# A change to a kernel

A Trainium2 kernel in Tile for eight cores. Each change is traced through the code before it is run; then its result is given, and at the end why.

## The inputs

From the reference program:

~~~python
kernel_name = 'mk_seq_preln_d1_jaxref_r8_d156d5'
~~~

The reference program's inputs, by name, type and shape, before any split over the cores:

~~~text
L0_attn_x: bfloat16 [8, 256, 128]
L0_attn_WQ: bfloat16 [1024, 128]
L0_attn_bQ: bfloat16 [1024]
L0_attn_WK: bfloat16 [1024, 128]
L0_attn_bK: bfloat16 [1024]
L0_attn_WV: bfloat16 [1024, 128]
L0_attn_bV: bfloat16 [1024]
L0_attn_WO: bfloat16 [128, 1024]
L0_attn_bO: bfloat16 [128]
L0_attn_Wg: bfloat16 [1024, 128]
L0_attn_bg: bfloat16 [1024]
L0_attn_alpha_logit: bfloat16 [16, 64]
L0_attn_ln_gamma: bfloat16 [128]
L0_attn_ln_beta: bfloat16 [128]
L0_ffn_W1: bfloat16 [8, 512, 128]
L0_ffn_W2: bfloat16 [8, 128, 512]
L0_ffn_Wr: bfloat16 [8, 128]
~~~

## The kernel

This version passes the check below.

~~~python
import concourse.bass as bass
from concourse import mybir
from concourse.masks import make_identity
BF = mybir.dt.bfloat16
F32 = mybir.dt.float32
I32 = mybir.dt.int32
AF = mybir.ActivationFunctionType
OP = mybir.AluOpType
CORES = ("core_a", "core_b", "hbm")
EPS = 1e-5
NT = 8
NG = 4
E, F = 8, 512
def input_shard_spec():
    return {"L0_attn_x": (CORES, None, None)}
def kernel(tc, ins, outs):
    nc = tc.nc
    with tc.sbuf_pool(name="sb", bufs=1) as sb, tc.psum_pool(name="ps", bufs=1) as ps:
        with tc.manual_schedule():
            body(tc, nc, ins, outs, sb, ps)
def body(tc, nc, ins, outs, sb, ps):
    V, S, G, P = nc.vector, nc.scalar, nc.gpsimd, nc.tensor
    out = outs[0]
    def tile(shape, dt, name):
        return sb.tile(shape, dt, name=name)
    def pproj(name, shape=(128, 2, 256), dt=F32):
        return ps.tile(list(shape), dt, name=name, tag="proj", bufs=4)
    x_sb = tile([128, 2, 128], BF, "x_sb")
    pk1 = tile([8, 128], BF, "pk1")
    pk2 = tile([2, 128], BF, "pk2")
    bias = tile([128, 1024], BF, "bias")
    wr = tile([8, 128], BF, "wr")
    bvb = tile([128, 1024], BF, "bvb")
    bob = tile([128, 128], BF, "bob")
    wT = {n: tile([128, 1, 1024], BF, n + "T") for n in ("WQ", "WK", "WV", "Wg")}
    woT = tile([128, 8, 128], BF, "woT")
    w1T = tile([128, 1, E * F], BF, "w1T")
    w2T = tile([128, 4, E * 128], BF, "w2T")
    def row(n):
        return ins[n].rearrange("(o c) -> o c", o=1)
    nc.sync.dma_start(out=x_sb[:], in_=ins["L0_attn_x"][0].rearrange("(j p) d -> p j d", p=128))
    nc.scalar.preload_act_table_set("natural_log_exp_and_others")
    nc.scalar.dma_start(out=pk1[:], in_=ins["L0_attn_alpha_logit"].rearrange("h i -> (h i)").rearrange("(n p) -> n p", p=128))
    nc.scalar.dma_start(out=pk2[0:1, :], in_=row("L0_attn_ln_gamma"))
    nc.scalar.dma_start(out=pk2[1:2, :], in_=row("L0_attn_ln_beta"))
    for n in ("WQ", "WK", "WV", "Wg"):
        nc.sync.dma_start_transpose(out=wT[n][:], in_=ins["L0_attn_" + n][:, :])
        if n == "WK":
            nc.sync.dma_start(out=bvb[:], in_=row("L0_attn_bV").to_broadcast([128, 1024]))
    nc.sync.dma_start(out=bob[:], in_=row("L0_attn_bO").to_broadcast([128, 128]))
    nc.sync.dma_start(out=wr[:], in_=ins["L0_ffn_Wr"][:, :])
    nc.sync.dma_start_transpose(out=woT[:], in_=ins["L0_attn_WO"][:, :])
    nc.sync.dma_start_transpose(out=w1T[:], in_=ins["L0_ffn_W1"].rearrange("e f d -> (e f) d"))
    nc.sync.dma_start_transpose(out=w2T[:], in_=ins["L0_ffn_W2"].rearrange("e d f -> (e d) f"))
    def causal(a, pattern):
        G.affine_select(out=a, in_=a, pattern=pattern, compare_op=OP.is_ge, fill=0.0, base=0, channel_multiplier=-1)
    def zero(eng, ap):
        eng.memset(ap.bitcast(F32), 0.0)
    KS = [tile([128, 4, 1152], BF, f"KS{i}") for i in range(2)]
    KL = tile([128, NT, 2, 128], BF, "KL")
    warm = tile([128, 512], BF, "warm")
    zero(V, bias[:])
    zero(V, warm[:])
    vb = tile([128, 1], F32, "vb")
    V.memset(vb[:], EPS * EPS)
    mhalf = tile([128, 2], F32, "mhalf")
    V.memset(mhalf[:], -0.5)
    zero(V, KS[0][:, 0:2, :].rearrange("p a b -> p (a b)"))
    S.copy(KL[:, :, :, 64:128], warm[:, 0:64].unsqueeze(1).unsqueeze(1).to_broadcast([128, NT, 2, 64]))
    ident = tile([128, 128], BF, "ident")
    make_identity(nc, ident[:])
    G.dma_start(out=bias[0:1, :], in_=row("L0_attn_bQ"))
    G.dma_start(out=bias[64:65, :], in_=row("L0_attn_bK"))
    G.dma_start(out=bias[32:33, :], in_=row("L0_attn_bg"))
    iot = tile([128, 73], F32, "iot")
    io8 = tile([128, 8], F32, "io8")
    G.iota(iot[:], pattern=[[-1, 73]], base=8, channel_multiplier=0, allow_small_or_imprecise_dtypes=True)
    zero(G, KS[0][:, 2:4, :].rearrange("p a b -> p (a b)"))
    mask = tile([128, 128], BF, "mask")
    G.memset(mask[:], 1.0)
    causal(mask[:], [[1, 128]])
    wps = ps.tile([128, 512], F32, name="wps", tag="S", bufs=2)
    def keep_warm(n):
        for _ in range(n):
            P.matmul(wps[:], warm[:, 0:128], warm[:], start=True, stop=True)
    keep_warm(3)
    st = tile([128, 2, 6], F32, "st")
    mv = tile([128, 2, 2], F32, "mv")
    lnv = tile([128, 2], F32, "lnv")
    rr = tile([128, 2, 2], F32, "rr")
    xn = tile([128, 2, 128], BF, "xn")
    gbf = tile([128, 2], F32, "gbf")
    lgf = tile([128, 8], F32, "lgf")
    nla = tile([128, 8], F32, "nla")
    xnT = tile([128, 256], BF, "xnT")
    wrT = tile([128, 8], BF, "wrT")
    arg = tile([128, NT, 73], F32, "arg")
    Et = tile([128, NT, 74], BF, "Et")
    Ft = tile([128, NT, 72], BF, "Ft")
    def args(eng, lo, hi):
        n = hi - lo
        eng.tensor_tensor(out=arg[:, lo:hi], in0=nla[:, lo:hi].unsqueeze(2).to_broadcast([128, n, 73]),
                          in1=iot[:].unsqueeze(1).to_broadcast([128, n, 73]), op=OP.mult)
    def exps(lo, hi):
        S.activation(Et[:, lo:hi, 0:73], arg[:, lo:hi], AF.Exp)
    def flip(eng, lo, hi):
        eng.tensor_copy(Ft[:, lo:hi, :], Et[:, lo:hi, 1:73][:, :, ::-1])
    sc = tile([128, 2, 2], F32, "sc")
    v1 = tile([128, 2], F32, "v1")
    def rstd(j):
        S.activation(lnv[:, j:j + 1], mv[:, j, 1:2], AF.Ln, scale=1.0 + EPS, bias=vb[:])
        S.activation(rr[:, 0, j:j + 1], lnv[:, j:j + 1], AF.Exp, scale=-0.5)
    pT = ps.tile([128, 256], BF, name="pT", tag="S", bufs=2)
    def normal(j):
        V.tensor_scalar(out=xn[:, j, :], in0=x_sb[:, j, :], scalar1=mv[:, j, 0:1], scalar2=rr[:, 0, j:j + 1],
                        op0=OP.subtract, op1=OP.mult)
        P.transpose(pT[:, j * 128:(j + 1) * 128], xn[:, j, :], ident[:])
    def affine(j):
        c = slice(j * 128, (j + 1) * 128)
        V.tensor_scalar(out=xnT[:, c], in0=pT[:, c], scalar1=gbf[:, 0:1], scalar2=gbf[:, 1:2], op0=OP.mult, op1=OP.add)
    for j in range(2):
        V.bn_stats(out=st[:, j, :], in_=x_sb[:, j, :])
        V.bn_aggr(out=mv[:, j, :], in_=st[:, j, :])
    V.tensor_scalar(out=v1[:], in0=mv[:, :, 1], scalar1=EPS, scalar2=None, op0=OP.add)
    rstd(0)
    pk1T = pproj("pk1T", (128, 8), BF)
    P.transpose(pk1T[:], pk1[:], ident[0:8, 0:8])
    keep_warm(2)
    V.tensor_scalar_max(lgf[:], pk1T[:], -9.7)
    S.activation(nla[:], lgf[:], AF.Exp, scale=-1.0)
    S.activation(nla[:], nla[:], AF.Ln, bias=1.0)
    pk2T = pproj("pk2T", (128, 2), BF)
    P.transpose(pk2T[:], pk2[:], ident[0:2, 0:2])
    normal(0)
    V.tensor_copy(gbf[:], pk2T[:])
    args(V, 0, 4)
    args(G, 4, 8)
    G.tensor_tensor(out=rr[:, 1, :], in0=v1[:], in1=mhalf[:], op=OP.pow)
    rstd(1)
    exps(0, 4)
    exps(4, 8)
    base = tile([128, 2, 128], F32, "base")
    xl = tile([128, 2, 128], F32, "xl")
    Qr = tile([128, NT, 256], BF, "Qr")
    Kr = tile([128, NT, 256], BF, "Kr")
    Gt = tile([128, NT, 256], BF, "Gt")
    Vt = tile([128, 2, 1024], BF, "Vt")
    QA = tile([128, NT, 128], BF, "QA")
    KA = tile([128, NT, 128], BF, "KA")
    QD = tile([128, NT, 256], BF, "QD")
    QL = tile([128, NT, 2, 64], BF, "QL")
    OG = tile([128, NT, 256], BF, "OG")
    AA = tile([128, 3, NT, 2, 128], BF, "AA")
    zero(G, AA[:, 0, 4:8, 1, :])
    x1 = tile([128, 2, 128], F32, "x1")
    def residual():
        for j in range(2):
            G.tensor_scalar(out=xl[:, j, :], in0=x_sb[:, j, :], scalar1=sc[:, 0, j:j + 1], scalar2=sc[:, 1, j:j + 1],
                            op0=OP.mult, op1=OP.add)
    def residual2():
        G.tensor_tensor(out=base[:], in0=xl[:], in1=bob[:].unsqueeze(1).to_broadcast([128, 2, 128]), op=OP.add)
    def tl(c):
        return slice(4 * c, 4 * c + 4)
    def tk(b):
        return slice(128 * b, 128 * b + 128)
    def copy(eng, dst, src):
        (S.copy if eng is S else V.tensor_copy)(dst, src)
    def bmm(o, rows, i, k, start):
        P.matmul(o, bias[rows, k * 128:(k + 1) * 128], ident[rows, i:i + 1].to_broadcast([rows.stop - rows.start, 128]),
                 start=start, stop=False, skip_group_check=True)
    def wmm(o, n, k, b):
        P.matmul(o, wT[n][:, 0, k * 128:(k + 1) * 128], xnT[:, tk(b)], start=False, stop=True, skip_group_check=True)
    def qkb(b, c, split=False):
        pq, pk = pproj("pq", (128, 4, 128)), pproj("pk", (128, 4, 128))
        full, top, bottom = slice(0, 128), slice(0, 64), slice(64, 128)
        for u in range(4):
            bmm(pq[:, u, :], top if split else full, 0, 4 * c + u, u == 0)
            bmm(pk[:, u, :], bottom if split else full, 64, 4 * c + u, u == 0)
        return pq, pk
    def qkw(b, c, t):
        for n, t in zip(("WQ", "WK"), t):
            for u in range(4):
                wmm(t[:, u, :], n, 4 * c + u, b)
    def qe(b, c, t, eng=S):
        copy(eng, Qr[:, tl(c), tk(b)], t[0][:])
    def ke(b, c, t, eng=S):
        copy(eng, Kr[:, tl(c), tk(b)], t[1][:])
    def vproj(b, c):
        pv = pproj("pv", (128, 512))
        o = slice(512 * c, 512 * c + 512)
        P.matmul(pv[:], xnT[:, tk(b)], wT["WV"][:, 0, o], start=True, stop=True)
        return lambda: V.tensor_tensor(out=Vt[:, b, o], in0=pv[:], in1=bvb[:, o], op=OP.add)
    def gproj(b, c):
        pg = pproj("pg", (128, 4, 128))
        for u in range(4):
            bmm(pg[:, u, :], slice(0, 128), 32, 4 * c + u, u == 0)
        for u in range(4):
            wmm(pg[:, u, :], "Wg", 4 * c + u, b)
        return lambda: S.activation(Gt[:, tl(c), tk(b)], pg[:], AF.Silu)
    def off(half, j):
        return 512 * half + 128 * j
    def tab(t, c, lo, n, blocks=None):
        v = t[:, tl(c), lo:lo + n]
        return v if blocks is None else v.unsqueeze(2).to_broadcast([128, 4, blocks, n])
    def decayD(b, c):
        a = tl(c)
        V.tensor_tensor(out=QD[:, a, tk(b)].rearrange("p a (b t) -> p a b t", t=16),
                        in0=Qr[:, a, tk(b)].rearrange("p a (b t) -> p a b t", t=16), in1=tab(Et, c, 0, 16, 8), op=OP.mult)
    def decayS(b, c, js=range(4)):
        a, i = tl(c), (2 * b + c) % 2
        k = Kr[:, a, tk(b)].rearrange("p a (h t) -> p a h t", h=2)
        ks = KS[i][:].rearrange("p a (q c) -> p a q c", q=2)
        for j in js:
            n = 16 * (j + 1)
            V.tensor_tensor(out=ks[:, :, :, 128 * j:128 * j + n], in0=k[:, :, :, 0:n], in1=tab(Ft, c, 56 - 16 * j, n, 2), op=OP.mult)
    def decayQL(eng, b, c):
        a = tl(c)
        eng.tensor_tensor(out=QL[:, a, b], in0=Qr[:, a, 128 * b + 64:128 * b + 128], in1=tab(Et, c, 8, 64), op=OP.mult)
    def decayKL(eng, b, c):
        a = tl(c)
        eng.tensor_tensor(out=KL[:, a, b, 0:64], in0=Kr[:, a, 128 * b:128 * b + 64], in1=tab(Ft, c, 0, 64), op=OP.mult)
    def decayK(c):
        a = tl(c)
        G.tensor_tensor(out=KA[:, a, 64:128], in0=Kr[:, a, 64:128], in1=tab(Ft, c, 0, 64), op=OP.mult)
        G.tensor_tensor(out=KA[:, a, 0:64], in0=KL[:, a, 0, 0:64], in1=Et[:, a, 72:73].to_broadcast([128, 4, 64]), op=OP.mult)
    def decayQ0(c):
        a = tl(c)
        G.tensor_tensor(out=QA[:, a, 0:64], in0=Qr[:, a, 128:192], in1=tab(Et, c, 8, 64), op=OP.mult)
    def decayQ1(c):
        a = tl(c)
        G.tensor_tensor(out=QA[:, a, 64:128], in0=QL[:, a, 1], in1=Et[:, a, 72:73].to_broadcast([128, 4, 64]), op=OP.mult)
    def score_tile():
        return ps.tile([128, 2, 512], F32, name="A", tag="S", bufs=2)
    def evac(A, i, c):
        S.copy(AA[:, i, tl(c)].rearrange("p u h t -> p h u t"), A[:].rearrange("p h (u t) -> p h u t", u=4))
    def half(A, h):
        return A[:, h].rearrange("p (u t) -> p u t", u=4)
    def evac_act(A, i, c, h):
        S.copy(AA[:, i, tl(c), h, :], half(A, h))
    def evac_dve(A, i, c, h):
        V.copy_predicated(AA[:, i, tl(c), h, :], mask[:].bitcast(mybir.dt.uint16).unsqueeze(1).to_broadcast([128, 4, 128]), half(A, h))
    def diag(b, c, h):
        causal(AA[:, b, tl(c), h, :], [[0, 4], [1, 128]])
    def scores(b, c, warmup=0):
        A = score_tile()
        for _ in range(warmup):
            P.matmul(A[:, 0, :], warm[:, 0:128], warm[:], start=True, stop=True, skip_group_check=True)
        i = (2 * b + c) % 2
        def mm(u, hh, lhs, rhs, o, n, start):
            r = slice(64 * hh, 64 * hh + 64)
            P.matmul(A[:, hh, u * 128 + o:u * 128 + o + n], lhs(r), rhs(r), start=start, stop=True, skip_group_check=True)
        for u in range(4):
            p = 4 * c + u
            for half in range(2):
                if half:
                    for hh in range(2):
                        mm(u, hh, lambda r: KL[r, p, b, :], lambda r: QL[r, p, b, :], 64, 64, True)
                for j in range(4):
                    o, t0 = off(half, j), 64 * half + 16 * j
                    for hh in range(2):
                        mm(u, hh, lambda r: KS[i][r, u, o:o + 128], lambda r: QD[r, p, b * 128 + t0:b * 128 + t0 + 16], t0, 16, half == 0)
        return A
    def cross(c):
        A = [pproj("X", (128, 512)) for _ in range(2)]
        for u in range(4):
            for hh in range(2):
                r = slice(64 * hh, 64 * hh + 64)
                P.matmul(A[hh][:, u * 128:u * 128 + 128], KA[r, 4 * c + u, :], QA[r, 4 * c + u, :], start=True, stop=True, skip_group_check=True)
        return [lambda eng, h=h: copy(eng, AA[:, 2, tl(c), h, :], A[h][:].rearrange("p (u t) -> p u t", u=4)) for h in range(2)]
    def av(b, c):
        O = pproj("O", (128, 4, 128))
        for u in range(4):
            p = 4 * c + u
            for s in range(b, -1, -1):
                for hh in range(2):
                    h = 2 * p + hh
                    P.matmul(O[64 * hh:64 * hh + 64, u, :], Vt[:, s, 64 * h:64 * h + 64], AA[:, 2 * b if s < b else b, p, hh, :],
                             start=s == b, stop=s == 0, skip_group_check=True)
        return lambda: V.tensor_tensor(out=OG[:, tl(c), tk(b)], in0=O[:], in1=Gt[:, tl(c), tk(b)], op=OP.mult)
    st2 = tile([128, 2, 6], F32, "st2")
    mv2 = tile([128, 2, 2], F32, "mv2")
    ve = tile([128, 2], F32, "ve")
    r2 = tile([128, 2], F32, "r2")
    xn2 = tile([128, 2, 128], BF, "xn2")
    x2T = tile([128, 256], BF, "x2T")
    lgt = tile([128, 2, 8], F32, "lgt")
    m8 = tile([128, 2, 8], F32, "m8")
    i8 = tile([128, 2, 8], mybir.dt.uint32, "i8")
    i8f = tile([128, 2, 8], F32, "i8f")
    w12 = tile([128, 2, 2], F32, "w12")
    dl = tile([128, 2], F32, "dl")
    gate = tile([128, 2, 8], F32, "gate")
    g2 = tile([128, 2, 8], F32, "g2")
    hT = tile([128, 2, E, 4, 128], BF, "hT")
    mine = tile([128, 2, 128], BF, "mine")
    xo = tile([128, 2, 128], F32, "xo")
    def wo(j):
        y = pproj("y", (128, 128))
        for p in range(NT):
            P.matmul(y[:], OG[:, p, j * 128:(j + 1) * 128], woT[:, p, :], start=p == 0, stop=p == NT - 1)
        def power():
            V.tensor_scalar(out=ve[:, j:j + 1], in0=mv2[:, j, 1:2], scalar1=EPS, scalar2=None, op0=OP.add)
            G.tensor_tensor(out=r2[:, j:j + 1], in0=ve[:, j:j + 1], in1=mhalf[:, 0:1], op=OP.pow)
        return (lambda: V.tensor_tensor(out=x1[:, j, :], in0=y[:], in1=base[:, j, :], op=OP.add),
                lambda: V.bn_stats(out=st2[:, j, :], in_=x1[:, j, :]),
                lambda: V.bn_aggr(out=mv2[:, j, :], in_=st2[:, j, :]),
                power)
    def ln2(j):
        V.tensor_scalar(out=xn2[:, j, :], in0=x1[:, j, :], scalar1=mv2[:, j, 0:1], scalar2=r2[:, j:j + 1],
                        op0=OP.subtract, op1=OP.mult)
    def ln2t(j):
        pT = pproj("pT2", (128, 128), BF)
        P.transpose(pT[:], xn2[:, j, :], ident[:])
        V.tensor_copy(x2T[:, j * 128:(j + 1) * 128], pT[:])
    def router(j):
        pl = pproj("pl", (128, 8))
        P.matmul(pl[:], x2T[:, j * 128:(j + 1) * 128], wrT[:], start=True, stop=True)
        V.max(out=m8[:, j, :], in_=pl[:])
        V.max_index(out=i8[:, j, :], in_max=m8[:, j, :], in_values=pl[:])
        V.tensor_tensor(out=dl[:, j:j + 1], in0=m8[:, j, 0:1], in1=m8[:, j, 1:2], op=OP.subtract)
        V.tensor_copy(i8f[:, j, :], i8[:, j, :])
        S.activation(dl[:, j:j + 1], dl[:, j:j + 1], AF.Tanh, scale=0.5)
    def gates(j):
        V.tensor_scalar(out=w12[:, j, 0:1], in0=dl[:, j:j + 1], scalar1=0.5, scalar2=0.5, op0=OP.mult, op1=OP.add)
        V.tensor_scalar(out=w12[:, j, 1:2], in0=dl[:, j:j + 1], scalar1=-0.5, scalar2=0.5, op0=OP.mult, op1=OP.add)
        V.tensor_scalar(out=gate[:, j, :], in0=io8[:], scalar1=i8f[:, j, 0:1], scalar2=w12[:, j, 0:1], op0=OP.is_equal, op1=OP.mult)
        V.tensor_scalar(out=g2[:, j, :], in0=io8[:], scalar1=i8f[:, j, 1:2], scalar2=w12[:, j, 1:2], op0=OP.is_equal, op1=OP.mult)
        V.tensor_tensor(out=gate[:, j, :], in0=gate[:, j, :], in1=g2[:, j, :], op=OP.add)
    def ffn1(j, q):
        def mm(ph, e):
            for k in range(4):
                P.matmul(ph[:, k, :], w1T[:, 0, e * F + k * 128:e * F + (k + 1) * 128], x2T[:, j * 128:(j + 1) * 128], start=True, stop=True)
        if (j, q) == (1, 3):
            for u in range(2):
                ph = ps.tile([128, 4, 128], F32, name="phl", tag="S", bufs=2) if u == 0 else pproj("phl", (128, 4, 128))
                mm(ph, 2 * q + u)
                S.activation(hT[:, j, 2 * q + u], ph[:], AF.Silu)
            return
        ph = ps.tile([128, 2, 4, 128], F32, name="ph", tag="S", bufs=2)
        for u in range(2):
            mm(ph[:, u], 2 * q + u)
        S.activation(hT[:, j, 2 * q:2 * q + 2], ph[:], AF.Silu)
    pys = {}
    def ffn2(j, q, defer=False):
        last = (j, q) == (1, 3)
        py = None if last else pproj("py", (128, 2, 128))
        for u in range(2):
            e = 2 * q + u
            o = pproj("pyl", (128, 128)) if last else py[:, u, :]
            for k in range(4):
                P.matmul(o[:] if last else o, hT[:, j, e, k, :], w2T[:, k, e * 128:(e + 1) * 128], start=k == 0, stop=k == 3)
            pys[j, e] = o[:] if last else o
        if not defer:
            combine(j, q)
    def combine(j, q):
        for u in range(2):
            e = 2 * q + u
            g = gate[:, j, e:e + 1]
            if e == 1:
                V.tensor_scalar(out=xo[:, j, :], in0=pys[j, e], scalar1=g, scalar2=None, op0=OP.mult)
                continue
            if e == E - 1:
                V.tensor_tensor(out=x1[:, j, :], in0=x1[:, j, :], in1=xo[:, j, :], op=OP.add)
            acc = xo if u and e < E - 1 else x1
            V.scalar_tensor_tensor(out=(mine if e == E - 1 else acc)[:, j, :], in0=pys[j, e], scalar=g, in1=acc[:, j, :],
                                   op0=OP.mult, op1=OP.add)
    every = tile([64, 2, 8, 2, 128], BF, "every")
    def exchange(j):
        with tc.collective(replica_groups=[list(range(8))], shared_outs=[every[:, j]], sems=1) as cc:
            (recv,) = cc.sems
            inc = cc.remote_dma_broadcast_einops(every[:, j], mine[:, j, :], remote_sem=recv, repeat="R (q s) f -> S q R s f", sizes={"s": 2})
            cc.wait_inc(recv, inc, acquire=[every[:, j]])
        nc.sync.dma_start(out=out[:, j * 128:(j + 1) * 128, :].rearrange("r (q s) d -> q r (s d)", s=2), in_=every[:, j].rearrange("q r s d -> q r (s d)"))
    def routerw():
        G.iota(io8[:], pattern=[[1, 8]], base=0, channel_multiplier=0, allow_small_or_imprecise_dtypes=True)
    def routerw2():
        wrp = pproj("wrp", (128, 8), BF)
        P.transpose(wrp[:], wr[:], ident[0:8, 0:8])
        V.tensor_copy(wrT[:], wrp[:])
    t00 = qkb(0, 0)
    affine(0)
    flip(V, 0, 4)
    qkw(0, 0, t00)
    qe(0, 0, t00)
    ke(0, 0, t00)
    normal(1)
    flip(V, 4, 8)
    affine(1)
    V.tensor_scalar(out=sc[:, 0, :], in0=rr[:, 1, :], scalar1=1.0, scalar2=None, op0=OP.add)
    V.scalar_tensor_tensor(out=sc[:, 1, :], in0=mv[:, :, 0], scalar=-1.0, in1=rr[:, 1, :], op0=OP.mult, op1=OP.mult)
    t01 = qkb(0, 1)
    qkw(0, 1, t01)
    zero(G, KS[1][:].rearrange("p a b -> p (a b)"))
    zero(G, AA[:, 1, 4:8, 1, :])
    decayD(0, 0)
    decayQL(V, 0, 0)
    decayKL(V, 0, 0)
    decayS(0, 0)
    qe(0, 1, t01)
    ke(0, 1, t01)
    residual()
    S.preload_act_table_set("silu_and_others")
    v00 = vproj(0, 0)
    v01 = vproj(0, 1)
    a00 = scores(0, 0, 3)
    decayD(0, 1)
    decayQL(G, 0, 1)
    decayKL(G, 0, 1)
    decayS(0, 1)
    v00()
    routerw()
    routerw2()
    g00 = gproj(0, 0)
    evac_act(a00, 0, 0, 0)
    evac_act(a00, 0, 0, 1)
    diag(0, 0, 0)
    diag(0, 0, 1)
    v01()
    g00()
    a01 = scores(0, 1, 1)
    evac_act(a01, 0, 1, 0)
    diag(0, 1, 0)
    evac_dve(a01, 0, 1, 1)
    g01 = gproj(0, 1)
    g01()
    t10 = qkb(1, 0)
    qkw(1, 0, t10)
    o00 = av(0, 0)
    o00()
    residual2()
    qe(1, 0, t10)
    ke(1, 0, t10)
    o01 = av(0, 1)
    o01()
    y0 = wo(0)
    t11 = qkb(1, 1)
    qkw(1, 1, t11)
    decayK(0)
    decayQ0(0)
    decayD(1, 0)
    decayQL(V, 1, 0)
    y0[0]()
    decayS(1, 0, (0, 1))
    y0[1]()
    decayKL(V, 1, 0)
    y0[2]()
    decayS(1, 0, (2,))
    decayQ1(0)
    y0[3]()
    decayK(1)
    decayS(1, 0, (3,))
    qe(1, 1, t11)
    ke(1, 1, t11)
    g10 = gproj(1, 0)
    g10()
    a10 = scores(1, 0)
    evac_act(a10, 1, 0, 0)
    evac_act(a10, 1, 0, 1)
    diag(1, 0, 0)
    diag(1, 0, 1)
    ln2(0)
    decayD(1, 1)
    decayQL(V, 1, 1)
    ln2t(0)
    decayQ0(1)
    decayQ1(1)
    decayKL(V, 1, 1)
    decayS(1, 1)
    c0 = cross(0)
    c0[0](S)
    c0[1](S)
    ffn1(0, 0)
    v10 = vproj(1, 0)
    v10()
    v11 = vproj(1, 1)
    a11 = scores(1, 1)
    evac_act(a11, 1, 1, 0)
    diag(1, 1, 0)
    evac_dve(a11, 1, 1, 1)
    v11()
    g11 = gproj(1, 1)
    g11()
    o10 = av(1, 0)
    ffn1(0, 1)
    o10()
    c1 = cross(1)
    c1[0](S)
    c1[1](V)
    router(0)
    ffn1(0, 2)
    gates(0)
    ffn2(0, 0, defer=True)
    o11 = av(1, 1)
    o11()
    combine(0, 0)
    y1 = wo(1)
    for f in y1:
        f()
    ffn2(0, 1)
    ffn1(0, 3)
    ln2(1)
    ffn2(0, 2)
    ln2t(1)
    ffn1(1, 0)
    router(1)
    ffn2(0, 3)
    exchange(0)
    ffn1(1, 1)
    gates(1)
    ffn2(1, 0)
    ffn1(1, 2)
    ffn2(1, 1)
    ffn1(1, 3)
    ffn2(1, 2)
    ffn2(1, 3)
    exchange(1)
~~~

## The check

Each version is built for the chip and then run in the instruction-level simulator with its race detector on. The run must end, and the outputs must be finite and agree with the reference within bounds. A version can fail by a data race, a semaphore race, a deadlock, NaN or inf, wrong values, a read of memory that it has not written, or a refusal by the build. The simulator fills memory that was never written with NaN and refuses most reads of bytes that still belong to an earlier tile. Tile gives a tile its slot at its first write; tiles of one tag take their slots in the order in which the code first writes them, while other ready work may be reordered; a deadlock over slots is found when the kernel is built.

## Change 1, to the kernel above

~~~diff
--- before.py
+++ after.py
@@ -56,8 +56,8 @@
         G.affine_select(out=a, in_=a, pattern=pattern, compare_op=OP.is_ge, fill=0.0, base=0, channel_multiplier=-1)
     def zero(eng, ap):
         eng.memset(ap.bitcast(F32), 0.0)
-    KS = [tile([128, 4, 1152], BF, f"KS{i}") for i in range(2)]
-    KL = tile([128, NT, 2, 128], BF, "KL")
+    KS = [tile([128, 4, 2, 4, 64], BF, f"KS{i}") for i in range(2)]
+    KL = tile([128, NT, 2, 64], BF, "KL")
     warm = tile([128, 512], BF, "warm")
     zero(V, bias[:])
     zero(V, warm[:])
@@ -65,8 +65,7 @@
     V.memset(vb[:], EPS * EPS)
     mhalf = tile([128, 2], F32, "mhalf")
     V.memset(mhalf[:], -0.5)
-    zero(V, KS[0][:, 0:2, :].rearrange("p a b -> p (a b)"))
-    S.copy(KL[:, :, :, 64:128], warm[:, 0:64].unsqueeze(1).unsqueeze(1).to_broadcast([128, NT, 2, 64]))
+    zero(V, KS[0][:].rearrange("p a q j s -> p (a q j s)"))
     ident = tile([128, 128], BF, "ident")
     make_identity(nc, ident[:])
     G.dma_start(out=bias[0:1, :], in_=row("L0_attn_bQ"))
@@ -75,14 +74,14 @@
     iot = tile([128, 73], F32, "iot")
     io8 = tile([128, 8], F32, "io8")
     G.iota(iot[:], pattern=[[-1, 73]], base=8, channel_multiplier=0, allow_small_or_imprecise_dtypes=True)
-    zero(G, KS[0][:, 2:4, :].rearrange("p a b -> p (a b)"))
+    zero(G, KS[1][:].rearrange("p a q j s -> p (a q j s)"))
     mask = tile([128, 128], BF, "mask")
     G.memset(mask[:], 1.0)
     causal(mask[:], [[1, 128]])
-    wps = ps.tile([128, 512], F32, name="wps", tag="S", bufs=2)
+    wps = ps.tile([128, 2, 512], F32, name="wps", tag="S", bufs=2)
     def keep_warm(n):
-        for _ in range(n):
-            P.matmul(wps[:], warm[:, 0:128], warm[:], start=True, stop=True)
+        for i in range(n):
+            P.matmul(wps[:, i % 2, :], warm[:, 0:128], warm[:], start=True, stop=True)
     keep_warm(3)
     st = tile([128, 2, 6], F32, "st")
     mv = tile([128, 2, 2], F32, "mv")
@@ -110,7 +109,7 @@
     def rstd(j):
         S.activation(lnv[:, j:j + 1], mv[:, j, 1:2], AF.Ln, scale=1.0 + EPS, bias=vb[:])
         S.activation(rr[:, 0, j:j + 1], lnv[:, j:j + 1], AF.Exp, scale=-0.5)
-    pT = ps.tile([128, 256], BF, name="pT", tag="S", bufs=2)
+    pT = ps.tile([128, 2, 1024], BF, name="pT", tag="S", bufs=2)[:, 0, 0:256]
     def normal(j):
         V.tensor_scalar(out=xn[:, j, :], in0=x_sb[:, j, :], scalar1=mv[:, j, 0:1], scalar2=rr[:, 0, j:j + 1],
                         op0=OP.subtract, op1=OP.mult)
@@ -150,8 +149,8 @@
     QD = tile([128, NT, 256], BF, "QD")
     QL = tile([128, NT, 2, 64], BF, "QL")
     OG = tile([128, NT, 256], BF, "OG")
-    AA = tile([128, 3, NT, 2, 128], BF, "AA")
-    zero(G, AA[:, 0, 4:8, 1, :])
+    AA = tile([128, 3, 2, NT, 128], BF, "AA")
+    zero(G, AA[:, 0, 1, 4:8, :])
     x1 = tile([128, 2, 128], F32, "x1")
     def residual():
         for j in range(2):
@@ -197,8 +196,6 @@
         for u in range(4):
             wmm(pg[:, u, :], "Wg", 4 * c + u, b)
         return lambda: S.activation(Gt[:, tl(c), tk(b)], pg[:], AF.Silu)
-    def off(half, j):
-        return 512 * half + 128 * j
     def tab(t, c, lo, n, blocks=None):
         v = t[:, tl(c), lo:lo + n]
         return v if blocks is None else v.unsqueeze(2).to_broadcast([128, 4, blocks, n])
@@ -209,20 +206,19 @@
     def decayS(b, c, js=range(4)):
         a, i = tl(c), (2 * b + c) % 2
         k = Kr[:, a, tk(b)].rearrange("p a (h t) -> p a h t", h=2)
-        ks = KS[i][:].rearrange("p a (q c) -> p a q c", q=2)
         for j in js:
             n = 16 * (j + 1)
-            V.tensor_tensor(out=ks[:, :, :, 128 * j:128 * j + n], in0=k[:, :, :, 0:n], in1=tab(Ft, c, 56 - 16 * j, n, 2), op=OP.mult)
+            V.tensor_tensor(out=KS[i][:, :, :, j, 0:n], in0=k[:, :, :, 0:n], in1=tab(Ft, c, 56 - 16 * j, n, 2), op=OP.mult)
     def decayQL(eng, b, c):
         a = tl(c)
         eng.tensor_tensor(out=QL[:, a, b], in0=Qr[:, a, 128 * b + 64:128 * b + 128], in1=tab(Et, c, 8, 64), op=OP.mult)
     def decayKL(eng, b, c):
         a = tl(c)
-        eng.tensor_tensor(out=KL[:, a, b, 0:64], in0=Kr[:, a, 128 * b:128 * b + 64], in1=tab(Ft, c, 0, 64), op=OP.mult)
+        eng.tensor_tensor(out=KL[:, a, b], in0=Kr[:, a, 128 * b:128 * b + 64], in1=tab(Ft, c, 0, 64), op=OP.mult)
     def decayK(c):
         a = tl(c)
         G.tensor_tensor(out=KA[:, a, 64:128], in0=Kr[:, a, 64:128], in1=tab(Ft, c, 0, 64), op=OP.mult)
-        G.tensor_tensor(out=KA[:, a, 0:64], in0=KL[:, a, 0, 0:64], in1=Et[:, a, 72:73].to_broadcast([128, 4, 64]), op=OP.mult)
+        G.tensor_tensor(out=KA[:, a, 0:64], in0=KL[:, a, 0], in1=Et[:, a, 72:73].to_broadcast([128, 4, 64]), op=OP.mult)
     def decayQ0(c):
         a = tl(c)
         G.tensor_tensor(out=QA[:, a, 0:64], in0=Qr[:, a, 128:192], in1=tab(Et, c, 8, 64), op=OP.mult)
@@ -231,34 +227,31 @@
         G.tensor_tensor(out=QA[:, a, 64:128], in0=QL[:, a, 1], in1=Et[:, a, 72:73].to_broadcast([128, 4, 64]), op=OP.mult)
     def score_tile():
         return ps.tile([128, 2, 512], F32, name="A", tag="S", bufs=2)
-    def evac(A, i, c):
-        S.copy(AA[:, i, tl(c)].rearrange("p u h t -> p h u t"), A[:].rearrange("p h (u t) -> p h u t", u=4))
     def half(A, h):
         return A[:, h].rearrange("p (u t) -> p u t", u=4)
     def evac_act(A, i, c, h):
-        S.copy(AA[:, i, tl(c), h, :], half(A, h))
+        S.copy(AA[:, i, h, tl(c), :], half(A, h))
     def evac_dve(A, i, c, h):
-        V.copy_predicated(AA[:, i, tl(c), h, :], mask[:].bitcast(mybir.dt.uint16).unsqueeze(1).to_broadcast([128, 4, 128]), half(A, h))
+        V.copy_predicated(AA[:, i, h, tl(c), :], mask[:].bitcast(mybir.dt.uint16).unsqueeze(1).to_broadcast([128, 4, 128]), half(A, h))
     def diag(b, c, h):
-        causal(AA[:, b, tl(c), h, :], [[0, 4], [1, 128]])
+        causal(AA[:, b, h, tl(c), :], [[0, 4], [1, 128]])
     def scores(b, c, warmup=0):
         A = score_tile()
         for _ in range(warmup):
             P.matmul(A[:, 0, :], warm[:, 0:128], warm[:], start=True, stop=True, skip_group_check=True)
         i = (2 * b + c) % 2
-        def mm(u, hh, lhs, rhs, o, n, start):
-            r = slice(64 * hh, 64 * hh + 64)
-            P.matmul(A[:, hh, u * 128 + o:u * 128 + o + n], lhs(r), rhs(r), start=start, stop=True, skip_group_check=True)
         for u in range(4):
             p = 4 * c + u
-            for half in range(2):
-                if half:
+            for j in range(4):
+                for q in range(2):
+                    t0 = 64 * q + 16 * j
                     for hh in range(2):
-                        mm(u, hh, lambda r: KL[r, p, b, :], lambda r: QL[r, p, b, :], 64, 64, True)
-                for j in range(4):
-                    o, t0 = off(half, j), 64 * half + 16 * j
-                    for hh in range(2):
-                        mm(u, hh, lambda r: KS[i][r, u, o:o + 128], lambda r: QD[r, p, b * 128 + t0:b * 128 + t0 + 16], t0, 16, half == 0)
+                        r = slice(64 * hh, 64 * hh + 64)
+                        P.matmul(A[64 * q:64 * q + 64, hh, u * 128 + t0:u * 128 + t0 + 16], KS[i][r, u, q, j, :],
+                                 QD[r, p, b * 128 + t0:b * 128 + t0 + 16], start=True, stop=True, skip_group_check=True)
+            for hh in range(2):
+                r = slice(64 * hh, 64 * hh + 64)
+                P.matmul(A[0:64, hh, u * 128 + 64:u * 128 + 128], KL[r, p, b, :], QL[r, p, b, :], start=True, stop=True, skip_group_check=True)
         return A
     def cross(c):
         A = [pproj("X", (128, 512)) for _ in range(2)]
@@ -266,7 +259,7 @@
             for hh in range(2):
                 r = slice(64 * hh, 64 * hh + 64)
                 P.matmul(A[hh][:, u * 128:u * 128 + 128], KA[r, 4 * c + u, :], QA[r, 4 * c + u, :], start=True, stop=True, skip_group_check=True)
-        return [lambda eng, h=h: copy(eng, AA[:, 2, tl(c), h, :], A[h][:].rearrange("p (u t) -> p u t", u=4)) for h in range(2)]
+        return [lambda eng, h=h: copy(eng, AA[:, 2, h, tl(c), :], A[h][:].rearrange("p (u t) -> p u t", u=4)) for h in range(2)]
     def av(b, c):
         O = pproj("O", (128, 4, 128))
         for u in range(4):
@@ -274,7 +267,7 @@
             for s in range(b, -1, -1):
                 for hh in range(2):
                     h = 2 * p + hh
-                    P.matmul(O[64 * hh:64 * hh + 64, u, :], Vt[:, s, 64 * h:64 * h + 64], AA[:, 2 * b if s < b else b, p, hh, :],
+                    P.matmul(O[64 * hh:64 * hh + 64, u, :], Vt[:, s, 64 * h:64 * h + 64], AA[:, 2 if s < b else b, hh, p, :],
                              start=s == b, stop=s == 0, skip_group_check=True)
         return lambda: V.tensor_tensor(out=OG[:, tl(c), tk(b)], in0=O[:], in1=Gt[:, tl(c), tk(b)], op=OP.mult)
     st2 = tile([128, 2, 6], F32, "st2")
@@ -386,27 +379,25 @@
     normal(1)
     flip(V, 4, 8)
     affine(1)
-    V.tensor_scalar(out=sc[:, 0, :], in0=rr[:, 1, :], scalar1=1.0, scalar2=None, op0=OP.add)
-    V.scalar_tensor_tensor(out=sc[:, 1, :], in0=mv[:, :, 0], scalar=-1.0, in1=rr[:, 1, :], op0=OP.mult, op1=OP.mult)
     t01 = qkb(0, 1)
     qkw(0, 1, t01)
-    zero(G, KS[1][:].rearrange("p a b -> p (a b)"))
-    zero(G, AA[:, 1, 4:8, 1, :])
+    zero(G, AA[:, 1, 1, 4:8, :])
     decayD(0, 0)
     decayQL(V, 0, 0)
     decayKL(V, 0, 0)
     decayS(0, 0)
     qe(0, 1, t01)
     ke(0, 1, t01)
-    residual()
     S.preload_act_table_set("silu_and_others")
     v00 = vproj(0, 0)
     v01 = vproj(0, 1)
     a00 = scores(0, 0, 3)
     decayD(0, 1)
-    decayQL(G, 0, 1)
-    decayKL(G, 0, 1)
     decayS(0, 1)
+    decayQL(V, 0, 1)
+    decayKL(V, 0, 1)
+    V.tensor_scalar(out=sc[:, 0, :], in0=rr[:, 1, :], scalar1=1.0, scalar2=None, op0=OP.add)
+    V.scalar_tensor_tensor(out=sc[:, 1, :], in0=mv[:, :, 0], scalar=-1.0, in1=rr[:, 1, :], op0=OP.mult, op1=OP.mult)
     v00()
     routerw()
     routerw2()
@@ -427,6 +418,7 @@
     qkw(1, 0, t10)
     o00 = av(0, 0)
     o00()
+    residual()
     residual2()
     qe(1, 0, t10)
     ke(1, 0, t10)
~~~

### Trace

1. Hunks in order. `KS` becomes two tiles `[128,4,2,4,64]`, and `KL` becomes `[128,NT,2,64]`. `KS[0]` is zeroed by V and `KS[1]` by G, and the `KL` padding copy goes. `wps` grows to `[128,2,512]`, with `keep_warm` alternating its two banks. `pT` becomes a 256-column slice of a two-bank tile, tag "S". `AA` becomes `[128,3,2,NT,128]`, and its zeroings follow. `off` and `evac` go. `decayS`, `decayKL` and `decayK` are re-indexed. Evacuations, `diag`, `cross` and `av` are re-indexed. `scores` uses 64-column stationaries that write half the partitions. The `sc` writes, `residual()` and the (0,1) QL/KL decays move; those two decays go to V.

2. Space. `KS` falls from 4·1152 to 4·2·4·64 = 2048 elements each, and `KL` halves. `AA` keeps its size. In PSUM, "proj" holds 4 × 2 KiB. "S" holds 2 slots of 4 KiB: `wps` is 2·512·4 = 4096 bytes, `pT` is 2·1024·2 = 4096 and A is 4096. The total stays 16 KiB, so nothing overflows.

3. Are the `KS` bytes right? The old write for q=1 started at 576 + 128j, while the old read was `off(1,j)` = 512 + 128j. Keys of half 1 therefore sat in stationary columns 64 to 64+n, which is A partitions 64 upward. The new write is `KS[i][:, :, :, j, 0:n]` and the new read is `KS[i][r, u, q, j, :]` to `A[64*q:64*q+64, ...]`, the same partitions. For j=0, n=16 and columns 16..63 are zero from the memset; for j=3, n=64 fills the row. With b=1, i = c again and the same n cells are overwritten, so the zeros persist. Both tiles are zeroed before their first read.

4. Does dropping the accumulation lose a term? In the old half 1, KL gave keys 0..63 with columns 64..127 padded by zeros, then `KS` added keys 64..127. The nonzero terms of these lay in disjoint partitions. Now `A[0:64, hh, u*128+64:u*128+128]` comes from KL and `A[64:128, ...]` from `KS` with q=1. Each is written once with `start=True`. A `first_mm` clears bits but not data, as the Trainium skill's PSUM page states, so neighbouring finished columns survive.

5. Is there a collision between row tiles? The operands start at partition 64·hh and the output bank is index hh. Row tile 0 writes only bank 0 of A and row tile 64 only bank 1. The q halves of one row tile share a bank, but they are different column tiles, which the PSUM page allows. The output starts at 0 or 64 with 64 stationary columns, which is legal. The new A writes raise no conflict.

6. Which cells of A are written? Take u=0, hh=1.
 - q=0, j=0..3 writes partitions 0..63, columns 0..63.
 - q=1, j=0..3 writes partitions 64..127, columns 64..127.
 - KL writes partitions 0..63, columns 64..127.
 - Partitions 64..127, columns 0..63 get nothing.
 
 The same holds for u=1,2,3 at 128u. The old version wrote that quadrant, because its stationary was 128 columns wide and `start=half == 0` covered all 128 partitions. The missing quadrant is wholly above the causal limit, so its value would be discarded, but the question is whether it is read.

7. The reads. `evac_act(a00, 0, 0, 0)` copies `half(A, h)`, which is `A[:, h]` with all 128 partitions and all 512 columns. For h=0, `scores(0, 0, 3)` first runs three warmup matmuls over `A[:, 0, :]`, so that bank is fully written by this tile. For h=1 no warmup touches `A[:, 1, :]`. `evac_act(a00, 0, 0, 1)` therefore reads partitions 64..127, columns 128u..128u+63, which a00 never wrote.

8. What lies in those bytes? First writes on tag "S", up to a11, are wps, pT, a00, a01, a10, ph of `ffn1(0, 0)`, a11. With two slots, a00 follows wps. `keep_warm(3)` and `keep_warm(2)` write both banks of wps with products of the zero tile, so the bytes hold finite zeros. Numerically `diag` then replaces the quadrant with 0.0. The bytes, however, were written under `wps`, an earlier tile, and a00 has not rewritten them. The stated check refuses such a read whatever the value.

9. Does the enlarged `wps` close this? It makes the stale data finite but does not make a00 the writer. No line in `score_tile`, `scores` or the evacuation writes or narrows the quadrant before the S.copy. The question stays open against the version.

10. The next score tile, a01, follows pT. `P.transpose(pT[:, ...])` writes only 512 bytes of bank 0, so bank 1 of that slot has no writer at all before a01. `scores(0, 1, 1)` warms only bank 0. `evac_dve(a01, 0, 1, 1)` takes `half(A, 1)` as data over 128 partitions, its quadrant never written by anything. The mask keeps NaN out of `AA`, whose cells were zeroed by `zero(G, AA[:, 0, 1, 4:8, :])`, yet the operand still covers unwritten bytes. This is a second fault of the same kind, and it needs no stale tile.

11. Later tiles. a10 has no warmup, so both its `evac_act` calls read a quadrant left from a00 or wps. a11 has none either; `evac_act(a11, 1, 1, 0)` and `evac_dve(a11, 1, 1, 1)` do the same.

12. The `AA` layout. Writers use `AA[:, i, h, tl(c), :]`. `av` reads `AA[:, 2 if s < b else b, hh, p, :]`; for b=1, s=0 the plane is 2, as 2·b gave, and otherwise it is b. `cross` writes plane 2 with h third. Zeroings at `[:, 0, 1, 4:8, :]` and `[:, 1, 1, 4:8, :]` match the two `evac_dve` targets. All consistent.

13. The moved work. `sc` is written by V after `decayKL(V, 0, 1)`, and `residual()` on G follows later and precedes `residual2()`, which reads `xl`. `rr[:, 1, :]` comes from the earlier G pow. QL and KL of (0,1) are written in the code after `scores(0, 0, 3)`, which reads only p=0..3, and before `scores(0, 1, 1)`. `decayK` reads `KL[:, a, 0]`, fully written. V's operands start at partition 0 and lie in SBUF, hence legal. No wait goes missing, since Tile makes the waits.

14. Slots. wps's last writes in `keep_warm(2)` precede pT's first write, and a00 comes after both. pT's readers, `affine(0)` and `affine(1)`, precede `scores`. No cycle appears.

15. Weighing. The arithmetic, layout, order and space hold. The certain fault on every schedule is the read of A's lower-left quadrant, met first at `evac_act(a00, 0, 0, 1)` with bytes of wps and next at `evac_dve(a01, 0, 1, 1)` with bytes never written. A pass would need both reads to be tolerated, since the values are masked away. The forecast is a refused read.

Verdict before the run: it reads memory that it has not written, or goes out of bounds (chance of passing: 13 in 100).

### Result

The version read memory that it had not written, or went out of bounds.

~~~text
concourse.bass_interp.WorkerFailure: Worker process crashed during simulation: 1 (exit code 1), 2 (exit code 1), 3 (exit code 1), 4 (exit code 1), 5 (exit code 1), 6 (exit code 1), 7 (exit code 1), 8 (exit code 1)
Worker 1 raised RuntimeError: Attempt to read data for psum tensor A_294 (id: 11) accessed memory that's potentially conflicting with
- wps_157 (line 81, id: 1)
(The other workers' errors are in this exception's `raised`, and on stderr.)
~~~

## Trying a fix

Steps 6 to 8 found it: A_294 is a00, wps_157 its slot's earlier tile, and `evac_act(a00, 0, 0, 1)` the likely read. Every score tile needs its lower-left quadrant written. Writing zeros in `scores` serves all evacuations and keeps the 64-column stationaries.

~~~diff
--- before.py
+++ after.py
@@ -241,4 +241,7 @@
             P.matmul(A[:, 0, :], warm[:, 0:128], warm[:], start=True, stop=True, skip_group_check=True)
         i = (2 * b + c) % 2
+        for hh in range(2):
+            r = slice(64 * hh, 64 * hh + 64)
+            P.matmul(A[64:128, hh, :], warm[r, 0:64], warm[r, :], start=True, stop=True, skip_group_check=True)
         for u in range(4):
             p = 4 * c + u
~~~

Two matmuls of zeros per score tile write partitions 64 to 127 of both banks; the later `start=True` writes overwrite the live cells, and the rest stay zero. Row tile 64·hh still writes only bank hh, each output is 512 columns, and no space is added. Partitions 0 to 63 were already covered. The remaining risk is a later fault that the first crash hid, perhaps in the moved decays or the new `AA` layout; the trace found none. Chance of passing: 88 in 100.

The patched version passed the check.

The run confirms the cause and the patch, for the simulator alone (the patched version was not run on a chip). Every score tile now writes zeros to the lower-left quadrant of both banks before its evacuations, so the fault is cured. The message names no reader, but a00 has only two, and the warmup matmuls wrote the whole bank that `evac_act(a00, 0, 0, 0)` reads, so by the code the read is that of `evac_act(a00, 0, 0, 1)`. The price is 2 matmuls per `scores` call, and half their 512 columns are rewritten by q=1; 64-column outputs per block would suffice.

## Why change 1 failed

The deciding rule is the stated check: the simulator refuses most reads of bytes that still belong to an earlier tile, this one included, whatever is discarded later. Before the change, the 128-column stationaries (`KS[i][r, u, o:o + 128]`) filled the quadrant.

By the code a chip would be unharmed (not run): `diag` fills the quadrant with 0.0, and in `evac_dve` the mask leaves the zeros of `AA`. The PSUM page describes old PSUM data as readable.

The trace in hindsight. The forecast before the run was right, and for the right cause: steps 6, 7 and 8 decide the case, and they hold. The recount agrees: 4·1152 = 4608 elements fall to 2048, `pT` has 512 bytes written, and "S" and "proj" fill 16 KiB.

The result settles the doubt in step 9: finite zeros left by the enlarged `wps` do not make the read acceptable. The reads in steps 10 and 11 were not reported, as the run stopped earlier, so it is not shown whether the checker also refuses the masked read of `evac_dve`. The patched version has none of them, because its zero matmuls run in every `scores` call. Its pass also fits the closures on layout, moved work and slots in steps 12 to 14.

To carry over. When a change makes the writes of a tile cover less, as a narrowed stationary does in PSUM partitions, list the written rectangles of the tile and compare them with the full extent of each read. A later select that discards the remainder does not stop this checker from refusing the read.
